# A change to a kernel

A Trainium2 kernel in raw Bass. Each change is traced through the code before it is run; then its result is given, and at the end why.

## The inputs

The reference program's inputs, by name, type and shape:

~~~text
x: float32 [4, 512, 512]
ctx_2048: float32 [4, 512, 512]
mask_1x1xSxS2_fc1: float32 [1, 1, 512, 512]
mask_Bx1xSxS2_ff1: float32 [4, 1, 512, 512]
L0_xattn_ln1_s: float32 [512]
L0_xattn_ln1_b: float32 [512]
L0_xattn_w_qkv: float32 [512, 1536]
L0_xattn_b_qkv: float32 [1536]
L0_xattn_w_ao: float32 [512, 512]
L0_xattn_b_ao: float32 [512]
L0_xattn_ln2_s: float32 [512]
L0_xattn_ln2_b: float32 [512]
L0_xattn_w_q: float32 [512, 512]
L0_xattn_b_q: float32 [512]
L0_xattn_w_kv: float32 [512, 1024]
L0_xattn_b_kv: float32 [1024]
L0_xattn_w_co: float32 [512, 512]
L0_xattn_b_co: float32 [512]
L0_xattn_ln3_s: float32 [512]
L0_xattn_ln3_b: float32 [512]
L0_xattn_w1: float32 [512, 2048]
L0_xattn_b1: float32 [2048]
L0_xattn_w2: float32 [2048, 512]
L0_xattn_b2: float32 [512]
L1_xattn_w_q: float32 [512, 512]
L1_xattn_w_k: float32 [512, 512]
L1_xattn_w_v: float32 [512, 512]
L1_xattn_w_o: float32 [512, 512]
L1_xattn_alpha: float32 []
~~~

## The kernel

This version passes the check below. Parts that the changes do not touch are left out, as marked.

~~~python
from contextlib import ExitStack
import concourse.bass as bass
from concourse import mybir
F32 = mybir.dt.float32
F32R = mybir.dt.float32r
ALU = mybir.AluOpType
ACT = mybir.ActivationFunctionType
P = 128
B, S, H = 4, 512, 512
NH, HD = 16, 32
T = S // P
C = H // P
FF = 4 * H
M = FF // P
GH = P // HD
G = NH // GH
TILES = NH * T
EPS = 1e-5
HI, LO = 0, 1
K, Q = 0, 1
PASSES = ((HI, HI), (LO, HI), (HI, LO))
def wait(eng, sem, value):
    if not isinstance(value, int) or value > 0:
        eng.wait_ge(sem, value)
def hold(dve, sem, value, cell):
    wait(dve, sem, value)
    dve.memset(cell, 0.0)
def over_batch(eng, step):
    step(0)
    with eng.Fori(1, B) as b:
        step(b)
class Place:
    def __init__(self, nc, ctx, phase):
        self.nc, self.ctx, self.phase, self.sems = nc, ctx, phase, []
    def sb(self, name, shape, dt=F32):
        return self.ctx.enter_context(self.nc.sbuf_tensor(f"{self.phase}_{name}", shape, dt))
    def sem(self, name):
        self.sems.append(self.ctx.enter_context(self.nc.semaphore(f"{self.phase}_{name}")))
        return self.sems[-1]
    def clear_sems(self):
        with self.nc.Block() as block:
            @block.sync
            def _(sp):
                for s in self.sems:
                    sp.sem_clear(s)
def chunks(w):
    return w.rearrange("(c p) n -> p c n", p=P)
def tiles(x, b):
    return x[b, :, :].rearrange("(t p) n -> p t n", p=P)
def row(v, n):
    return v.rearrange("(a n) -> a n", a=1).broadcast_to([P, n])
def project_phase(nc, name, ps, ident, x_in, sources, scratch):
# ... lines 53 to 58 left out
    STATS = 2 * T + 1
# ... lines 60 to 101 left out
        def source_of(n):
            return max(s for s in range(ns) if first[s] <= n)
        def following(s, b, ahead):
            if s + 1 < ns:
                return s + 1, b
            return None if ahead is None else (0, ahead)
        def turn_at(s):
            count = first[s + 1] - first[s]
            start = count // 2 if sources[(s + 1) % ns][1] else 0
            return [first[s] + min(count - 1, start + c) for c in range(C)]
        def over_ahead(eng, step):
            step(0, 1)
            with eng.Fori(1, B - 1) as b:
                step(b, b + 1)
            step(B - 1, None)
        @block.sync
        def _(sp):
            for _, norm, _ in sources:
                if norm:
                    sp.dma_start(ln_s[:], norm[0]).then_inc(ln_in, 16)
                    sp.dma_start(ln_b[:], norm[1]).then_inc(ln_in, 16)
            for i, (weights, bias, slot) in enumerate(blocks):
                sp.dma_start(staged[:, i], chunks(weights)).then_inc(w_in[i], 16)
                if slot is not None:
                    sp.dma_start(bcol[:, i, :], bias).then_inc(bias_in, 16)
                else:
                    sp.dma_start(brow[:], row(bias, H)).then_inc(bias_in, 16)
            for s in range(1, ns):
                sp.dma_start(xt[s][:], tiles(sources[s][0], 0)).then_inc(x_in[s], 16)
            def step(b, ahead):
                for n in range(outs):
                    if ahead is not None:
                        for s in range(1, ns):
                            if n == first[s]:
                                if sources[s][1]:
                                    sp.wait_ge(normed, b * T + T)
                                else:
                                    sp.wait_ge(turned[s], b * C + C)
                                sp.dma_start(xt[s][:], tiles(sources[s][0], ahead)).then_inc(x_in[s], 16)
                    wait(sp, ready, b * outs + n + 1)
                    blk, g = divmod(n, G)
                    slot = blocks[blk][2]
                    if slot is not None:
                        to = scratch["heads"][slot, b, g, :, :, :]
                        sp.dma_start(to.rearrange("k p n -> p k n"), out[:, n % 4].bitcast(F32))\
                          .then_inc(stored[n % 4], 16)
                    else:
                        sp.dma_start(scratch["v"][b, :, g, :], out[:, n % 4, 0, :].bitcast(F32))\
                          .then_inc(stored[n % 4], 16)
            over_ahead(sp, step)
            for s in stored:
                sp.wait_ge(s, 16 * B * outs // 4)
        @block.gpsimd
        def _(pool):
            pool.dma_start(xt[0][:], tiles(sources[0][0], 0)).then_inc(x_in[0], 16)
            with pool.Fori(1, B) as b:
                if sources[0][1]:
                    pool.wait_ge(normed, b * T)
                else:
                    pool.wait_ge(turned[0], b * C)
                pool.dma_start(xt[0][:], tiles(sources[0][0], b)).then_inc(x_in[0], 16)
        @block.scalar
        def _(act):
            def root(b):
                act.wait_ge(stat, b * STATS + 2 * T)
                act.activation(std[:], mv[:, :, 1], ACT.Sqrt, bias=eps[:, 0:1]).then_inc(std_done, 1)
            def take(s, b, c):
                wait(act, cut[s], (b - 1) * C + c + 1)
                act.wait_ge(turned[s], b * C + c + 1)
                if sources[s][1]:
                    act.activation(full[s][:, c], turn_bank(c), ACT.Identity, bias=ln_b[:, c:c + 1],
                                   scale=ln_s[:, c:c + 1]).then_inc(full_done[s], 1)
                else:
                    act.activation(full[s][:, c], turn_bank(c), ACT.Copy).then_inc(full_done[s], 1)
            def round_chunk(s, b, c):
                act.wait_ge(full_done[s], b * C + c + 1)
                if c < C - 1:
                    wait(act, chunk_free[s], (b - 1) * (C - 1) + c + 1)
                else:
                    wait(act, made, (b - 1) * outs + first[s + 1])
                act.activation(xT[s][:, HI, c], full[s][:, c], ACT.Copy).then_inc(hi_done[s], 1)
            def step(b, ahead):
                for n in range(outs):
                    s = source_of(n)
                    to_do = following(s, b, ahead)
                    if n == first[s + 1] - 1 and to_do:
                        for c in range(C):
                            if turn_at(s)[c] >= n - 1:
                                take(*to_do, c)
                        for c in range(C):
                            round_chunk(*to_do, c)
                    if n in to_round:
                        blk, g = divmod(n, G)
                        wait(act, stored[n % 4], 16 * (b * (outs // 4) + n // 4))
                        act.wait_ge(made, b * outs + n + 1)
                        act.activation(out[:, n % 4, HI], made_bank(n), ACT.Identity, bias=bcol[:, blk, g:g + 1])\
                           .then_inc(rounded, 1)
                    if to_do:
                        if n == first[s] and sources[to_do[0]][1]:
                            root(to_do[1])
                        if n < first[s + 1] - 1:
                            for c in range(C):
                                if turn_at(s)[c] + 1 == n:
                                    take(*to_do, c)
            act.wait_ge(eps_set, 1)
            if sources[0][1]:
                act.wait_ge(ln_in, 32)
                root(0)
            for c in range(C):
                take(0, 0, c)
            for c in range(C):
                round_chunk(0, 0, c)
            for i in range(nb):
                act.wait_ge(w_in[i], 16)
                act.activation(w[:, i, HI], staged[:, i], ACT.Copy).then_inc(w_hi, 1)
            act.wait_ge(bias_in, 16 * nb)
            act.wait_ge(ln_in, 32)
            over_ahead(act, step)
        @block.vector
        def _(dve):
            def statistics(s, b):
                dve.wait_ge(x_in[s], 16 * b + 16)
                for t in range(T):
                    dve.bn_stats(stats[:, t, :], xt[s][:, t, :]).then_inc(stat, 1)
                hold(dve, stat, b * STATS + T, held[:, 0:1])
                for t in range(T):
                    dve.bn_aggr(mv[:, t, :], stats[:, t, :]).then_inc(stat, 1)
            def normalise(s, b):
                dve.wait_ge(std_done, b + 1)
                dve.reciprocal(rstd[:], std[:]).then_inc(stat, 1)
                dve.wait_ge(stat, b * STATS + STATS)
                wait(dve, turned[s], b * C)
                for t in range(T):
                    dve.tensor_scalar(xh[s][:, t, :], xt[s][:, t, :], mv[:, t, 0:1], rstd[:, t:t + 1],
                                      ALU.subtract, ALU.mult).then_inc(normed, 1)
            def rest_of_chunk(s, b, c):
                dve.wait_ge(hi_done[s], b * C + c + 1)
                dve.tensor_tensor(xT[s][:, LO, c], full[s][:, c], xT[s][:, HI, c].bitcast(F32), ALU.subtract)\
                   .then_inc(cut[s], 1)
            def step(b, ahead):
                for n in range(outs):
                    s = source_of(n)
                    to_do = following(s, b, ahead)
                    if n == first[s + 1] - 1 and to_do:
                        for c in range(C):
                            rest_of_chunk(*to_do, c)
                    if n in to_round:
                        blk, g = divmod(n, G)
                        dve.wait_ge(rounded, b * len(to_round) + to_round.index(n) + 1)
                        dve.scalar_tensor_tensor(out[:, n % 4, LO], made_bank(n), bcol[:, blk, g:g + 1],
                                                 out[:, n % 4, HI].bitcast(F32), ALU.add, ALU.subtract)\
                           .then_inc(ready, 1)
                    else:
                        wait(dve, stored[n % 4], 16 * (b * (outs // 4) + n // 4))
                        dve.wait_ge(made, b * outs + n + 1)
                        dve.tensor_tensor(out[:, n % 4, 0].bitcast(F32), made_bank(n), brow[:], ALU.add)\
                           .then_inc(ready, 1)
                    if to_do and sources[to_do[0]][1]:
                        if n == first[s]:
                            statistics(*to_do)
                        if n == first[s] + 1:
                            normalise(*to_do)
            dve.memset(eps[:], EPS).then_inc(eps_set, 1)
            if sources[0][1]:
                statistics(0, 0)
                normalise(0, 0)
            for c in range(C):
                rest_of_chunk(0, 0, c)
            for i in range(nb):
                dve.wait_ge(w_hi, i + 1)
                dve.tensor_tensor(w[:, i, LO], staged[:, i], w[:, i, HI].bitcast(F32), ALU.subtract)\
                   .then_inc(w_lo, 1)
            dve.wait_ge(bias_in, 16 * nb)
            over_ahead(dve, step)
        @block.tensor
        def _(pe):
            def turn(s, b, c):
                if s > 0:
                    pe.wait_ge(full_done[s - 1], b * C + c + 1)
                else:
                    wait(pe, full_done[ns - 1], (b - 1) * C + c + 1)
                if c == 0:
                    if sources[s][1]:
                        pe.wait_ge(normed, b * T + T)
                    else:
                        pe.wait_ge(x_in[s], 16 * b + 16)
                for t in range(T):
                    mm = pe.transpose(turn_bank(c)[:, t * P:(t + 1) * P], xh[s][:, t, c * P:(c + 1) * P], ident[:])
                mm.then_inc(turned[s], 1)
            def step(b, ahead):
                for n in range(outs):
                    s = source_of(n)
                    to_do = following(s, b, ahead)
                    blk, g = divmod(n, G)
                    part = slice(g * P, (g + 1) * P)
                    if isinstance(b, int) and b == 0 and g == 0:
                        pe.wait_ge(w_lo, blk + 1)
                    wait(pe, ready, b * outs + n - 3)
                    for c in range(C):
                        if n == first[s]:
                            pe.wait_ge(cut[s], b * C + c + 1)
                        for k, (a, m) in enumerate(PASSES):
                            if blocks[blk][2] is not None:
                                lhsT, rhs = w[:, blk, a, c, part], xT[s][:, m, c, :]
                            else:
                                lhsT, rhs = xT[s][:, a, c, part], w[:, blk, m, c, :]
                            mm = pe.matmul(made_bank(n), lhsT, rhs, start=(c == 0 and k == 0),
                                           stop=(c == C - 1 and k == 2))
                        if c == C - 1:
                            mm.then_inc(made, 1)
                        elif n == first[s + 1] - 1:
                            mm.then_inc(chunk_free[s], 1)
                    for c in range(C):
                        if to_do and turn_at(s)[c] == n:
                            turn(*to_do, c)
            for c in range(C):
                turn(0, 0, c)
            over_ahead(pe, step)
        work.close()
        pl.clear_sems()
def attention_phase(nc, name, ps, ident, scratch, q_slot, k_slot, mask, w_o, b_o, x, x_out):
    per_seq_mask = mask.shape[0] == B
    SLOTS = 8
    RING = 8
    BANKS = 2
    TURN_BANKS = 4
    ADD_LAG = 1
    LAG = 5
    TAKE_LAG = LAG - 2
    with ExitStack() as ctx, ExitStack() as work:
        pl = Place(nc, ctx, name)
        qs = pl.sb("qs", [3 * HD, SLOTS, S], F32R)
        ks = pl.sb("ks", [3 * HD, SLOTS, S], F32R)
        v = pl.sb("v", [P, T, H])
        msk = pl.sb("msk", [P, T, S])
        away = pl.sb("away", [P, T, S])
        tile = pl.sb("tile", [P, RING, S])
        least = pl.sb("least", [P, RING])
        held = pl.sb("held", [P, 2])
        rowsum = pl.sb("rowsum", [P, 2, GH, T])
        inv = pl.sb("inv", [P, GH, T])
        spread = pl.sb("spread", [P, T, GH, HD])
        ones = pl.sb("ones", [P, GH, HD])
        scale = pl.sb("scale", [P, S])
        pT = pl.sb("pT", [P, 2, GH, T, S])
        cn = pl.sb("cn", [P, S])
        cT = pl.sb("cT", [P, 2, G, S], F32R)
        w = pl.sb("w", [P, 2, C, H], F32R)
        xt = pl.sb("xt", [P, T, H])
        brow = pl.sb("brow", [P, H])
        xo = pl.sb("xo", [P, 2, H])
        staged = pT[:, 0, :, 0, :]
        w_in, w_hi, w_lo = pl.sem("w_in"), pl.sem("w_hi"), pl.sem("w_lo")
        head_in = [pl.sem(f"head_in{i}") for i in range(SLOTS)]
        v_in, x_in = pl.sem("v_in"), pl.sem("x_in")
        mask_in = [pl.sem(f"mask_in{t}") for t in range(T)]
        away_done = pl.sem("away_done")
        scores = pl.sem("scores")
        masked = pl.sem("masked")
        added = pl.sem("added")
        probs = pl.sem("probs")
        turned = pl.sem("turned")
        taken = pl.sem("taken")
        ones_set = pl.sem("ones_set")
        inv_done = pl.sem("inv_done")
        spread_done = pl.sem("spread_done")
        scale_turned = pl.sem("scale_turned")
        scale_done = pl.sem("scale_done")
        ctx_made = pl.sem("ctx_made")
        ctx_done = pl.sem("ctx_done")
        ctx_hi, ctx_lo = pl.sem("ctx_hi"), pl.sem("ctx_lo")
        with_bias = pl.sem("with_bias")
        out_made = pl.sem("out_made")
        out_ready = pl.sem("out_ready")
        stored = [pl.sem(f"stored{i}") for i in range(2)]
        score_bank = lambda i: ps[:, i % BANKS, :]
        turn_bank = lambda i: ps[:, BANKS + i % TURN_BANKS, :]
        ctx_bank = ps[:, 6, :]
        scale_bank = ps[:, 7, :]
        out_bank = lambda t: ps[:, 7 - t % 2, :]
        block = work.enter_context(nc.Block())
        def over_sequences(eng, step, late):
            step(0, None)
            with eng.Fori(1, B) as b:
                step(b, b - 1)
            for i in range(TILES):
                late(B - 1, i)
        INV_AT = 3
        PV_AT = 7
        SCALE_AT = 8
        CTX_AT = 10
        CUT_AT = 10
        CUT0_AT = 34
        OUT_AT = (16, 19, 26, 30)
        OUT_STEPS = 3
        OUT_TAKE_AT = (18, 21, 29, 33)
        STORE_AT = (12, 12, 14, 15)
        @block.sync
        def _(sp):
            sp.dma_start(staged, chunks(w_o)).then_inc(w_in, 16)
            sp.dma_start(brow[:], row(b_o, H)).then_inc(w_in, 16)
            if not per_seq_mask:
                for t in range(T):
                    sp.dma_start(msk[:, t], mask[0, 0, t * P:(t + 1) * P, :]).then_inc(mask_in[t], 16)
            def late(b, h):
                for t in range(T):
                    if h == STORE_AT[t]:
                        wait(sp, out_ready, b * T + t + 1)
                        sp.dma_start(x_out[b, t * P:(t + 1) * P, :], xo[:, t % 2, :]).then_inc(stored[t % 2], 16)
            def load_mask(b):
                for t in range(T):
                    wait(sp, masked, b * TILES - T + t + 1)
                    sp.dma_start(msk[:, t], mask[b, 0, t * P:(t + 1) * P, :]).then_inc(mask_in[t], 16)
            def step(b, before):
                if per_seq_mask and before is None:
                    load_mask(b)
                for h in range(NH):
                    if per_seq_mask and before is not None and h == SLOTS - 1:
                        load_mask(b)
                    g, j = divmod(h, GH)
                    s, mine = h % SLOTS, slice(j * HD, (j + 1) * HD)
                    wait(sp, scores, b * TILES + (h - SLOTS + 1) * T)
                    q, k = (scratch["heads"][n, b, g, :, mine, :] for n in (q_slot, k_slot))
                    sp.dma_start(qs[0:2 * HD, s].bitcast(F32), q)\
                      .then_inc(head_in[s], 16)
                    sp.dma_start(qs[2 * HD:3 * HD, s].bitcast(F32), q[HI]).then_inc(head_in[s], 16)
                    sp.dma_start(ks[0:HD, s].bitcast(F32), k[HI]).then_inc(head_in[s], 16)
                    sp.dma_start(ks[HD:3 * HD, s].bitcast(F32), k).then_inc(head_in[s], 16)
                    if h == SLOTS - 1:
                        wait(sp, ctx_made, b * G)
                        sp.dma_start(v[:], scratch["v"][b, :, :, :]).then_inc(v_in, 16)
                    if before is not None:
                        late(before, h)
                    if h == NH - 1:
                        wait(sp, out_ready, b * T)
                        sp.dma_start(xt[:], tiles(x, b)).then_inc(x_in, 16)
            over_sequences(sp, step, late)
            for s in stored:
                sp.wait_ge(s, 16 * B * T // 2)
        @block.gpsimd
        def _(pool):
            def spread_group(b, g):
                wait(pool, inv_done, b * G + g + 1)
                wait(pool, scale_turned, b * G + g)
                for t in range(T):
                    pool.tensor_tensor(spread[:, t], inv[:, :, t:t + 1].broadcast_to([P, GH, HD]), ones[:],
                                       ALU.mult).then_inc(spread_done, 1)
            def rest_of_group(b, g):
                wait(pool, ctx_hi, b * G + g + 1)
                pool.tensor_tensor(cT[:, LO, g], cn[:], cT[:, HI, g].bitcast(F32), ALU.subtract).then_inc(ctx_lo, 1)
            def late(b, i):
                if i == 4:
                    spread_group(b, G - 1)
                if i == 8:
                    rest_of_group(b, G - 1)
            def step(b, before):
                if before is not None:
                    late(before, 4)
                    late(before, 8)
                for g in range(G - 1):
                    spread_group(b, g)
                    rest_of_group(b, g)
                wait(pool, x_in, 16 * b + 16)
                for t in range(T):
                    pool.tensor_tensor(xt[:, t, :], xt[:, t, :], brow[:], ALU.add).then_inc(with_bias, 1)
            pool.memset(ones[:], 1.0).then_inc(ones_set, 1)
            pool.wait_ge(ones_set, 1)
            pool.wait_ge(w_in, 32)
            over_sequences(pool, step, late)
        @block.scalar
        def _(act):
            def end_group(b, g, i):
                if i == SCALE_AT:
                    wait(act, scale_turned, b * G + g + 1)
                    wait(act, ctx_done, b * G + g)
                    act.activation(scale[:], scale_bank, ACT.Copy).then_inc(scale_done, 1)
                if i == CUT_AT and g > 0:
                    round_ctx(b, g)
            def round_ctx(b, g):
                wait(act, ctx_done, b * G + g + 1)
                if g == 0:
                    wait(act, out_made, b * T)
                act.activation(cT[:, HI, g], cn[:], ACT.Copy).then_inc(ctx_hi, 1)
            def take(b, n):
                h, t = divmod(n, T)
                g, j = divmod(h, GH)
                if n % (GH * T) == 0:
                    wait(act, ctx_made, b * G + g - 1)
                act.wait_ge(turned, b * TILES + n + 1)
                act.activation(pT[:, g % 2, j, :, t * P:(t + 1) * P],
                               turn_bank(n).rearrange("p (k q) -> p k q", k=T), ACT.Copy).then_inc(taken, 1)
            def late(b, i):
                if i < TAKE_LAG:
                    take(b, TILES - TAKE_LAG + i)
                if i < GH * T:
                    end_group(b, G - 1, i)
            def step(b, before):
                for i in range(TILES):
                    h, t = divmod(i, T)
                    g, j = divmod(h, GH)
                    if t == 0 and j == 0:
                        wait(act, inv_done, b * G + g - 1)
                    act.wait_ge(added, b * TILES + i + 1)
                    act.activation(tile[:, i % RING], tile[:, i % RING], ACT.Exp, scale=-1.0,
                                   bias=least[:, i % RING:i % RING + 1],
                                   accum_out=rowsum[:, g % 2, j, t:t + 1]).then_inc(probs, 1)
                    if before is not None:
                        late(before, i)
                    if i >= TAKE_LAG:
                        take(b, i - TAKE_LAG)
                    if g > 0:
                        end_group(b, g - 1, i % (GH * T))
                    if i == CUT0_AT:
                        round_ctx(b, 0)
            act.wait_ge(w_in, 32)
            act.activation(w[:, HI], staged, ACT.Copy).then_inc(w_hi, 1)
            act.wait_ge(w_lo, 1)
            over_sequences(act, step, late)
        @block.vector
        def _(dve):
            def add(b, n):
                t = n % T
                dve.tensor_tensor_reduce(out=tile[:, n % RING], in0=tile[:, n % RING], in1=away[:, t, :],
                                         scale=1.0, scalar=3.0e38, op0=ALU.add, op1=ALU.min,
                                         accum_out=least[:, n % RING:n % RING + 1]).then_inc(added, 1)
            def end_group(b, g, i):
                if i == INV_AT:
                    wait(dve, probs, b * TILES + (g + 1) * GH * T)
                    wait(dve, spread_done, (b * G + g) * T)
                    dve.reciprocal(inv[:], rowsum[:, g % 2]).then_inc(inv_done, 1)
                if i == CTX_AT:
                    wait(dve, scale_done, b * G + g + 1)
                    wait(dve, ctx_made, b * G + g + 1)
                    wait(dve, ctx_lo, b * G + g)
                    dve.tensor_tensor(cn[:], ctx_bank, scale[:], ALU.mult).then_inc(ctx_done, 1)
            def out_tile(b, t):
                wait(dve, with_bias, b * T + t + 1)
                wait(dve, stored[t % 2], 16 * (b * (T // 2) + t // 2))
                wait(dve, out_made, b * T + t + 1)
                dve.tensor_tensor(xo[:, t % 2], out_bank(t), xt[:, t, :], ALU.add).then_inc(out_ready, 1)
            def late(b, i):
                if i < GH * T:
                    end_group(b, G - 1, i)
                if i in OUT_TAKE_AT:
                    out_tile(b, OUT_TAKE_AT.index(i))
            def last_adds(b):
                hold(dve, masked, b * TILES + TILES, held[:, 0:1])
                for n in range(TILES - ADD_LAG, TILES):
                    add(b, n)
            def make_away(b, t):
                dve.wait_ge(mask_in[t], 16 * b + 16)
                dve.tensor_scalar(away[:, t, :], msk[:, t, :], -10000.0, 10000.0, ALU.mult, ALU.add)\
                   .then_inc(away_done, 1)
            def step(b, before):
                new_mask = per_seq_mask or before is None
                for i in range(TILES):
                    if new_mask and i < T:
                        make_away(b, i)
                    wait(dve, turned, b * TILES + i - RING + 1)
                    wait(dve, scores, b * TILES + i + 1)
                    wait(dve, masked, b * TILES + i - ADD_LAG + 1)
                    if new_mask and ADD_LAG <= i < T + ADD_LAG:
                        dve.wait_ge(away_done, b * T + i - ADD_LAG + 1)
                    dve.scalar_tensor_tensor(tile[:, i % RING], score_bank(i), -float(HD) ** -0.5, msk[:, i % T, :],
                                             ALU.mult, ALU.mult).then_inc(masked, 1)
                    if i >= ADD_LAG:
                        add(b, i - ADD_LAG)
                    elif before is not None:
                        add(before, TILES + i - ADD_LAG)
                    if before is not None:
                        late(before, i)
                    if i >= GH * T:
                        end_group(b, i // (GH * T) - 1, i % (GH * T))
            dve.wait_ge(w_hi, 1)
            dve.tensor_tensor(w[:, LO], staged, w[:, HI].bitcast(F32), ALU.subtract).then_inc(w_lo, 1)
            step(0, None)
            with dve.Fori(1, B) as b:
                step(b, b - 1)
            last_adds(B - 1)
            for i in range(TILES):
                late(B - 1, i)
        @block.tensor
        def _(pe):
            def turn(b, n):
                wait(pe, taken, b * TILES + n - TURN_BANKS + 1)
                wait(pe, probs, b * TILES + n + 1)
                for k in range(T):
                    mm = pe.transpose(turn_bank(n)[:, k * P:(k + 1) * P], tile[:, n % RING, k * P:(k + 1) * P], ident[:])
                mm.then_inc(turned, 1)
            def end_group(b, g, i):
                if i == SCALE_AT:
                    wait(pe, spread_done, (b * G + g + 1) * T)
                    if g < 2:
                        wait(pe, out_ready, (b - 1) * T + (1, 3)[g])
                    for t in range(T):
                        mm = pe.transpose(scale_bank[:, t * P:(t + 1) * P],
                                          spread[:, t].rearrange("p j d -> p (j d)"), ident[:])
                    mm.then_inc(scale_turned, 1)
                if PV_AT <= i < PV_AT + T:
                    k = i - PV_AT
                    if k == 0:
                        if g == 0:
# ... lines 604 to 629 left out
            def late(b, i):
                if i < LAG:
                    turn(b, TILES - LAG + i)
                if i < GH * T:
                    end_group(b, G - 1, i)
                for t in range(T):
                    if OUT_AT[t] <= i < OUT_AT[t] + OUT_STEPS:
                        out_tile(b, t, i - OUT_AT[t])
            def step(b, before):
                for i in range(TILES):
                    h, t = divmod(i, T)
                    s = h % SLOTS
                    if t == 0:
                        use = b * (NH // SLOTS) + h // SLOTS + 1
                        pe.wait_ge(head_in[s], 64 * use)
                    wait(pe, masked, b * TILES + i - BANKS + 1)
                    pe.matmul(score_bank(i), qs[:, s, t * P:(t + 1) * P], ks[:, s, :], start=True, stop=True)\
                      .then_inc(scores, 1)
                    if i >= LAG:
                        turn(b, i - LAG)
                    if before is not None:
                        late(before, i)
                    if i >= GH * T:
                        end_group(b, i // (GH * T) - 1, i % (GH * T))
# ... lines 654 to 656 left out
def mlp_phase(nc, name, ps, ident, x_in, x, norm, w1, b1, w2, b2, x_out):
    STATS = 2 * T + 1
    PAIRS = M // 2
    with ExitStack() as ctx, ExitStack() as work:
# ... lines 661 to 704 left out
        PREPARE_AT = 2
        TURN_AT = 6
        block = work.enter_context(nc.Block())
        def over_ahead(eng, step):
            step(0, 1)
            with eng.Fori(1, B - 1) as b:
                step(b, b + 1)
            step(B - 1, None)
        @block.sync
        def _(sp):
            for to, src in ((ln_s[:], norm[0]), (ln_b[:], norm[1]), (b1c[:], b1), (brow[:], row(b2, H))):
                sp.dma_start(to, src).then_inc(par_in, 16)
            for n in range(2 * PAIRS):
                wait(sp, w_lo, n - 1)
                j = n // 2
                if n % 2 == 0:
                    sp.dma_start(staged_piece(n), chunks(w1[:, j * 2 * P:(j + 1) * 2 * P])).then_inc(staged_in[0], 16)
                else:
                    sp.dma_start(staged[:, 1].rearrange("p (m n) -> p m n", n=H), chunks(w2[j * 2 * P:(j + 1) * 2 * P, :]))\
                      .then_inc(staged_in[1], 16)
            def step(b):
                for t in range(T):
                    sp.wait_ge(out_ready, b * T + t + 1)
                    sp.dma_start(x_out[b, t * P:(t + 1) * P, :], xo[:, t % 2, :]).then_inc(stored[t % 2], 16)
            over_batch(sp, step)
            for s in stored:
                sp.wait_ge(s, 16 * B * T // 2)
        @block.gpsimd
        def _(pool):
            def add_bias(b):
                wait(pool, out_ready, b * T)
                for t in range(T):
                    pool.tensor_tensor(xb[:, t, :], xt[:, t, :], brow[:], ALU.add).then_inc(with_bias, 1)
            def step(b):
                add_bias(b)
                pool.wait_ge(normed, b * T + T)
                pool.wait_ge(with_bias, b * T + T)
                pool.dma_start(xt[:], tiles(x, b + 1)).then_inc(x_in, 16)
                pool.wait_ge(x_in, 16 * b + 32)
            pool.dma_start(xt[:], tiles(x, 0)).then_inc(x_in, 16)
            pool.wait_ge(par_in, 64)
            pool.wait_ge(x_in, 16)
            step(0)
            with pool.Fori(1, B - 1) as b:
                step(b)
            add_bias(B - 1)
        @block.scalar
        def _(act):
            def root(b):
                act.wait_ge(stat, b * STATS + 2 * T)
                act.activation(std[:], mv[:, :, 1], ACT.Sqrt, bias=eps[:, 0:1]).then_inc(std_done, 1)
            def take(b, c):
                wait(act, cut, (b - 1) * C + c + 1)
                act.wait_ge(turned, b * C + c + 1)
                act.activation(full[:, c], turn_bank(c), ACT.Identity, bias=ln_b[:, c:c + 1],
                               scale=ln_s[:, c:c + 1]).then_inc(full_done, 1)
            def round_chunk(b, c):
                act.wait_ge(full_done, b * C + c + 1)
                if c < C - 1:
                    wait(act, chunk_free, (b - 1) * (C - 1) + c + 1)
                else:
                    wait(act, hid_made, b * M)
                act.activation(xT[:, HI, c], full[:, c], ACT.Copy).then_inc(hi_done, 1)
            def round_weights(n):
                act.wait_ge(staged_in[n % 2], 16 * (n // 2 + 1))
                act.activation(piece(n, HI), staged_piece(n), ACT.Copy).then_inc(w_hi, 1)
            def step(b, ahead):
                for m in range(M):
                    if isinstance(b, int) and b == 0:
                        for n in range(m + 4, m + 5):
                            if n < 2 * PAIRS:
                                round_weights(n)
                    if m == M - 1 and ahead is not None:
                        for c in range(C):
                            round_chunk(ahead, c)
                    n = b * M + m
                    wait(act, gel_cut, n - 1)
                    act.wait_ge(hid_made, n + 1)
                    act.activation(gel[:, m % 2], hid_bank(m), ACT.Gelu_apprx_tanh, bias=b1c[:, m:m + 1])\
                       .then_inc(gel_done, 1)
                    if ahead is not None:
                        if m == PREPARE_AT:
                            root(ahead)
                        if TURN_AT < m <= TURN_AT + C:
                            take(ahead, m - TURN_AT - 1)
            act.wait_ge(par_in, 64)
            act.wait_ge(eps_set, 1)
            root(0)
            for c in range(C):
                take(0, c)
            for c in range(C):
                round_chunk(0, c)
            for n in range(4):
                round_weights(n)
            over_ahead(act, step)
        @block.vector
        def _(dve):
            def statistics(b):
                dve.wait_ge(x_in, 16 * b + 16)
                for t in range(T):
                    dve.bn_stats(stats[:, t, :], xt[:, t, :]).then_inc(stat, 1)
                hold(dve, stat, b * STATS + T, held[:, 0:1])
                for t in range(T):
                    dve.bn_aggr(mv[:, t, :], stats[:, t, :]).then_inc(stat, 1)
            def normalise(b):
                dve.wait_ge(std_done, b + 1)
                dve.reciprocal(rstd[:], std[:]).then_inc(stat, 1)
                dve.wait_ge(stat, b * STATS + STATS)
                wait(dve, turned, b * C)
                for t in range(T):
                    dve.tensor_scalar(xh[:, t, :], xt[:, t, :], mv[:, t, 0:1], rstd[:, t:t + 1],
                                      ALU.subtract, ALU.mult).then_inc(normed, 1)
            def rest_of_chunk(b, c):
                dve.wait_ge(hi_done, b * C + c + 1)
                dve.tensor_tensor(xT[:, LO, c], full[:, c], xT[:, HI, c].bitcast(F32), ALU.subtract)\
                   .then_inc(cut, 1)
            def rest_of_weights(n):
                dve.wait_ge(w_hi, n + 1)
                dve.tensor_tensor(piece(n, LO), staged_piece(n), piece(n, HI).bitcast(F32), ALU.subtract)\
                   .then_inc(w_lo, 1)
            def step(b, ahead):
                for m in range(M):
                    if isinstance(b, int) and b == 0:
                        for n in range(m + 4, m + 5):
                            if n < 2 * PAIRS:
                                rest_of_weights(n)
                    if m == M - 1 and ahead is not None:
                        for c in range(C):
                            rest_of_chunk(ahead, c)
                    n = b * M + m
                    if m >= 2:
                        dve.wait_ge(hid_used, b * (M - 1) + m - 1)
                    dve.wait_ge(gel_done, n + 1)
                    dve.tensor_copy(hT[:, m % 2, HI], gel[:, m % 2]).then_inc(gel_hi, 1)
                    dve.wait_ge(gel_hi, n + 1)
                    dve.tensor_tensor(hT[:, m % 2, LO], gel[:, m % 2], hT[:, m % 2, HI].bitcast(F32), ALU.subtract)\
                       .then_inc(gel_cut, 1)
                    if ahead is not None:
                        if m == PREPARE_AT:
                            statistics(ahead)
                        if m == PREPARE_AT + 1:
                            normalise(ahead)
                dve.wait_ge(with_bias, b * T + T)
                for t in range(T):
                    wait(dve, stored[t % 2], 16 * (b * (T // 2) + t // 2))
                    dve.wait_ge(tile_made, b * T + t + 1)
                    dve.tensor_tensor(xo[:, t % 2], out_bank(t), xb[:, t, :], ALU.add).then_inc(out_ready, 1)
            dve.memset(eps[:], EPS).then_inc(eps_set, 1)
            statistics(0)
            normalise(0)
            for c in range(C):
                rest_of_chunk(0, c)
            for n in range(4):
                rest_of_weights(n)
            over_ahead(dve, step)
        @block.tensor
        def _(pe):
            def turn(b, c):
                if c < 2:
                    wait(pe, full_done, (b - 1) * C + C - 1 + c)
                else:
                    pe.wait_ge(full_done, b * C + c - 1)
                if c == 0:
                    pe.wait_ge(normed, b * T + T)
                for t in range(T):
                    mm = pe.transpose(turn_bank(c)[:, t * P:(t + 1) * P], xh[:, t, c * P:(c + 1) * P], ident[:])
                mm.then_inc(turned, 1)
            def step(b, ahead):
                for m in range(M + 2):
                    if m < M:
                        if isinstance(b, int) and b == 0 and m % 2 == 0:
                            pe.wait_ge(w_lo, m + 1)
                        wait(pe, gel_done, b * M + m - 1)
                        for c in range(C):
                            if m == 0:
                                pe.wait_ge(cut, b * C + c + 1)
                            for n, (a, r) in enumerate(PASSES):
                                mm = pe.matmul(hid_bank(m), w1s[:, a, c, m * P:(m + 1) * P], xT[:, r, c, :],
                                               start=(c == 0 and n == 0), stop=(c == C - 1 and n == 2))
                            if c == C - 1:
                                mm.then_inc(hid_made, 1)
                            elif m == M - 1:
                                mm.then_inc(chunk_free, 1)
                    k = m - 2
                    if k >= 0:
                        if isinstance(b, int) and b == 0 and k % 2 == 0:
                            pe.wait_ge(w_lo, k + 2)
                        pe.wait_ge(gel_cut, b * M + k + 1)
                        for t in range(T):
                            if k == 0:
                                wait(pe, out_ready, (b - 1) * T + t + 1)
                            for n, (a, r) in enumerate(PASSES):
                                mm = pe.matmul(out_bank(t), hT[:, k % 2, a, t * P:(t + 1) * P], w2s[:, r, k, :],
                                               start=(k == 0 and n == 0), stop=(k == M - 1 and n == 2))
                            if k == M - 1:
                                mm.then_inc(tile_made, 1)
                        if k < M - 1:
                            mm.then_inc(hid_used, 1)
                    if ahead is not None and TURN_AT <= m < TURN_AT + C:
                        turn(ahead, m - TURN_AT)
            for c in range(C):
                turn(0, c)
            over_ahead(pe, step)
        work.close()
        pl.clear_sems()
def last_phase(nc, name, ps, ident, e_in, x, enc, w_q, w_k, w_v, w_o, alpha, x_out):
    with ExitStack() as ctx, ExitStack() as work:
# ... lines 912 to 949 left out
        N = 2 * C
        KQ, WOT, VO = range(3)
# ... lines 952 to 956 left out
        def over_ahead(eng, step):
            step(0, 1)
            with eng.Fori(1, B - 1) as b:
                step(b, b + 1)
            step(B - 1, None)
        @block.sync
        def _(sp):
            sp.dma_start(wk[:], chunks(w_k)).then_inc(kq_in, 16)
            sp.dma_start(wq[:], chunks(w_q)).then_inc(kq_in, 16)
            sp.dma_start(xt[:, 0], tiles(x, 0)).then_inc(x_in, 16)
            sp.dma_start(wo[:], chunks(w_o)).then_inc(vo_in, 16)
            sp.dma_start(wv[:], chunks(w_v)).then_inc(vo_in, 16)
            sp.dma_start(al[:], alpha.rearrange("(a n) -> a n", a=1).broadcast_to([P, 1])).then_inc(vo_in, 16)
            def step(b, ahead):
                if ahead is not None:
                    sp.wait_ge(turned, ahead * N)
                    sp.wait_ge(x_kept, ahead)
                    sp.dma_start(xt[:, 0], tiles(x, ahead)).then_inc(x_in, 16)
                for t in range(T):
                    sp.wait_ge(out_ready, b * T + t + 1)
                    sp.dma_start(x_out[b, t * P:(t + 1) * P, :], xo[:, t % 2, :]).then_inc(stored[t % 2], 16)
            over_ahead(sp, step)
            for s in stored:
                sp.wait_ge(s, 16 * B * T // 2)
        @block.gpsimd
        def _(pool):
            pool.dma_start(xt[:, 1], tiles(enc, 0)).then_inc(e_in, 16)
            with pool.Fori(1, B) as b:
                pool.wait_ge(turned, b * N - C)
                pool.dma_start(xt[:, 1], tiles(enc, b)).then_inc(e_in, 16)
        @block.scalar
        def _(act):
            def round_turned(b, n):
                act.wait_ge(turned, b * N + n + 1)
                if n == 0:
                    wait(act, made, b * N)
                if n == C:
                    wait(act, scores, b * T)
                act.activation(xT[:, 1 - n // C, HI, n % C], turn_bank(n), ACT.Copy).then_inc(turn_hi, 1)
            def round_made(b, n):
                act.wait_ge(made, b * N + n + 1)
                if n == 0:
                    wait(act, scores, b * T)
                if n == C:
                    wait(act, delta, b * T)
                to = gT[:, HI, n, :] if n < C else u[:, HI, n - C, :]
                act.activation(to, bank4(n), ACT.Copy).then_inc(made_hi, 1)
            def keep(b):
                act.wait_ge(x_in, 16 * b + 16)
                wait(act, out_ready, b * T)
                act.activation(kept[:], xt[:, 0], ACT.Copy).then_inc(x_kept, 1)
            def round_probs(b, t):
                wait(act, delta, b * T + t - 1)
                act.wait_ge(p_turned, b * T + t + 1)
                act.activation(pT[:, t % 2, HI].rearrange("p k q -> p (k q)"), p_bank(t), ACT.Copy).then_inc(p_hi, 1)
            def prepare(b):
                for n in range(N):
                    round_made(b, n)
                keep(b)
            def step(b, ahead):
                for t in range(T):
                    act.wait_ge(least_done, b * T + t + 1)
                    if t == 0:
                        wait(act, inv_done, b)
                    act.activation(sc[:, t], sc[:, t], ACT.Exp, scale=-1.0, bias=least[:, t:t + 1],
                                   accum_out=rowsum[:, t:t + 1]).then_inc(probs, 1)
                for t in range(T):
                    round_probs(b, t)
                    if ahead is not None:
                        round_turned(ahead, t)
                if ahead is not None:
                    for c in range(C):
                        round_turned(ahead, C + c)
                    prepare(ahead)
            for n in range(C):
                round_turned(0, n)
            for n in range(3 * C):
                i, c = divmod(n, C)
                if n == C:
                    for k in range(C):
                        round_turned(0, C + k)
                act.wait_ge(pre_made, n + 1)
                to = woT[:, c, :] if i == WOT else (kq if i == KQ else vo)[:, HI, c, :]
                act.activation(to, bank4(n), ACT.Copy).then_inc(pre_hi, 1)
            prepare(0)
            over_ahead(act, step)
        @block.vector
        def _(dve):
            def rest_of_turned(b, n):
                which = 1 - n // C
                dve.wait_ge(turn_hi, b * N + n + 1)
                dve.tensor_tensor(xT[:, which, LO, n % C], turn_bank(n), xT[:, which, HI, n % C].bitcast(F32),
                                  ALU.subtract).then_inc(cut, 1)
            def rest_of_made(b, n):
                dve.wait_ge(made_hi, b * N + n + 1)
                to = gT[:, :, n, :] if n < C else u[:, :, n - C, :]
                dve.tensor_tensor(to[:, LO], bank4(n), to[:, HI].bitcast(F32), ALU.subtract).then_inc(made_cut, 1)
            def rest_of_probs(b, t):
                dve.wait_ge(p_hi, b * T + t + 1)
                dve.tensor_tensor(pT[:, t % 2, LO].rearrange("p k q -> p (k q)"), p_bank(t),
                                  pT[:, t % 2, HI].rearrange("p k q -> p (k q)").bitcast(F32),
                                  ALU.subtract).then_inc(p_cut, 1)
            def output(b, t):
                if t == 0:
                    dve.wait_ge(by_done, b + 1)
                    dve.wait_ge(x_kept, b + 1)
                wait(dve, stored[t % 2], 16 * (b * (T // 2) + t // 2))
                dve.wait_ge(delta, b * T + t + 1)
                dve.scalar_tensor_tensor(xo[:, t % 2], bank4(t), by[:, t:t + 1], kept[:, t, :],
                                         ALU.mult, ALU.add).then_inc(out_ready, 1)
            def step(b, ahead):
                for t in range(T):
                    dve.wait_ge(scores, b * T + t + 1)
                    wait(dve, p_turned, (b - 1) * T + t + 1)
                    dve.tensor_scalar(sc[:, t], score_bank(t), -float(H) ** -0.5, None, ALU.mult, ALU.min,
                                      accum_out=least[:, t:t + 1]).then_inc(least_done, 1)
                for t in range(T):
                    rest_of_probs(b, t)
                    if ahead is not None:
                        rest_of_turned(ahead, t)
                    if t == 1:
                        dve.wait_ge(probs, b * T + T)
                        dve.reciprocal(inv[:], rowsum[:]).then_inc(inv_done, 1)
                        dve.wait_ge(inv_done, b + 1)
                        dve.tensor_scalar(by[:], inv[:], al[:, 0:1], None, ALU.mult).then_inc(by_done, 1)
                    if t >= 2:
                        output(b, t - 2)
                for t in range(2, T):
                    if ahead is not None:
                        rest_of_turned(ahead, C + t - 2)
                    output(b, t)
                if ahead is not None:
                    for n in range(C + T - 2, N):
                        rest_of_turned(ahead, n)
                    for n in range(N):
                        rest_of_made(ahead, n)
# ... lines 1093 to 1121 left out
            def product(bank, stationary, moving):
                n = 0
                for c in range(C):
                    for a, r in PASSES:
                        mm = pe.matmul(bank, stationary(a, c), moving(r, c), start=(n == 0), stop=(n == 3 * C - 1))
                        n += 1
                return mm
# ... lines 1129 to 1143 left out
            def turn_probs(b, t):
                pe.wait_ge(probs, b * T + t + 1)
                wait(pe, p_cut, b * T + t - 1)
                for k in range(T):
                    mm = pe.transpose(p_bank(t)[:, k * P:(k + 1) * P], sc[:, t, k * P:(k + 1) * P], ident[:])
                mm.then_inc(p_turned, 1)
            def weigh(b, t):
                pe.wait_ge(made_cut, b * N + C + T)
                pe.wait_ge(p_cut, b * T + t + 1)
                product(bank4(t), lambda a, c: pT[:, t % 2, a, c, :], lambda r, c: u[:, r, c, :]).then_inc(delta, 1)
            def step(b, ahead):
                pe.wait_ge(cut, b * N + N)
                pe.wait_ge(made_cut, b * N + C)
                for t in range(T):
                    if t >= 2:
                        pe.wait_ge(least_done, b * T + t - 1)
                    part = slice(t * P, (t + 1) * P)
                    product(score_bank(t), lambda a, c: xT[:, 0, a, c, part], lambda r, c: gT[:, r, c, :])\
                        .then_inc(scores, 1)
                for t in range(T + 2):
                    if t < T:
                        turn_probs(b, t)
                        if ahead is not None:
                            turn(ahead, t)
                    if 1 <= t <= T:
                        weigh(b, t - 1)
                    if ahead is not None and t >= T - 1:
                        turn(ahead, C + t - T + 1)
                if ahead is not None:
                    turn(ahead, N - 1)
                    for n in range(N):
                        make(ahead, n)
# ... lines 1176 to 1203 left out
def layer_and_cross_attention_kernel(nc, a, out):
    with ExitStack() as ctx:
        scratch = {
            "heads": nc.dram_tensor("heads", [2, B, G, 2, P, S], F32, kind="Internal").ap(),
            "v": nc.dram_tensor("v_scratch", [B, P, T, H], F32, kind="Internal").ap(),
        }
        x1 = nc.dram_tensor("x1", [B, S, H], F32, kind="Internal").ap()
        x2 = nc.dram_tensor("x2", [B, S, H], F32, kind="Internal").ap()
        x3 = nc.dram_tensor("x3", [B, S, H], F32, kind="Internal").ap()
        ps = ctx.enter_context(nc.psum_tensor("ps", [P, 8, S], F32))
        ident = ctx.enter_context(nc.sbuf_tensor("ident", [P, P], F32))
        zeroed = ctx.enter_context(nc.semaphore("zeroed"))
        ident_set = ctx.enter_context(nc.semaphore("ident_set"))
        x_in = {n: ctx.enter_context(nc.semaphore(f"{n}_x_in")) for n in ("self_qkv", "cross_kvq", "mlp", "last")}
        with nc.Block() as block:
            @block.gpsimd
            def _(pool):
                nc.gpsimd.memset(ident[:], 0.0).then_inc(zeroed, 1)
                pool.wait_ge(zeroed, 1)
                nc.gpsimd.affine_select(out=ident[:], in_=ident[:], compare_op=ALU.not_equal, fill=1.0, base=0,
                                        pattern=[[-1, P]], channel_multiplier=1).then_inc(ident_set, 1)
                pool.wait_ge(ident_set, 1)
# ... lines 1226 to 1247 left out
_INS = ["x", "ctx_2048", "mask_1x1xSxS2_fc1", "mask_Bx1xSxS2_ff1", "L0_xattn_ln1_s", "L0_xattn_ln1_b",
# ... lines 1249 to 1252 left out
_COLUMNS = ["L0_xattn_ln1_s", "L0_xattn_ln1_b", "L0_xattn_b_qkv", "L0_xattn_ln2_s", "L0_xattn_ln2_b",
            "L0_xattn_b_q", "L0_xattn_b_kv", "L0_xattn_ln3_s", "L0_xattn_ln3_b", "L0_xattn_b1"]
def kernel(**inputs):
# ... lines 1256 to 1263 left out
    for name, a in given.items():
        a = _np.ascontiguousarray(a)
        arrays[f"in_{name}"] = a
        args[name] = nc.dram_tensor(f"in_{name}", a.shape, _mybir.dt.from_np(a.dtype), kind="ExternalInput").ap()
    out = nc.dram_tensor("out_0", (B, S, H), F32, kind="ExternalOutput").ap()
# ... lines 1269 to 1272 left out
~~~

## The check

Each version is built for the chip and then run in the instruction-level simulator with its race detector on. The run must end, and the outputs must be finite and agree with the reference within bounds. A version can fail by a data race, a semaphore race, a deadlock, NaN or inf, wrong values, a read of memory that it has not written, or a refusal by the build. The simulator fills memory that was never written with NaN and refuses most reads of bytes that still belong to an earlier tile.

## Change 1, to the kernel above

~~~diff
--- before.py
+++ after.py
@@ -326,8 +326,8 @@
     BANKS = 2
     TURN_BANKS = 4
     ADD_LAG = 1
-    LAG = 5
-    TAKE_LAG = LAG - 2
+    LAG = 6
+    TAKE_LAG = LAG - 3
     with ExitStack() as ctx, ExitStack() as work:
         pl = Place(nc, ctx, name)
         qs = pl.sb("qs", [3 * HD, SLOTS, S], F32R)
@@ -387,14 +387,14 @@
             for i in range(TILES):
                 late(B - 1, i)
         INV_AT = 3
-        PV_AT = 7
+        PV_AT = 8
         SCALE_AT = 8
-        CTX_AT = 10
-        CUT_AT = 10
+        CTX_AT = 11
+        CUT_AT = 11
         CUT0_AT = 34
-        OUT_AT = (16, 19, 26, 30)
+        OUT_AT = (15, 18, 26, 30)
         OUT_STEPS = 3
-        OUT_TAKE_AT = (18, 21, 29, 33)
+        OUT_TAKE_AT = (17, 20, 29, 33)
         STORE_AT = (12, 12, 14, 15)
         @block.sync
         def _(sp):
~~~

### Trace

1. The diff, hunk by hunk.
 - Hunk 1: `LAG` 5 to 6, `TAKE_LAG = LAG - 3`, so it stays 3. It shifts when PE's `turn` runs relative to the scores (`tile` ring, turn banks 2 to 5; `turned`, `taken`, `probs`).
 - Hunk 2: `PV_AT` 7 to 8 (ctx bank 6, `ctx_made`). `CTX_AT` 10 to 11 (DVE, `ctx_done`). `CUT_AT` 10 to 11 (Activation, `ctx_hi`). `OUT_AT` becomes (15, 18, 26, 30), with tiles 2 and 3 unmoved. `OUT_TAKE_AT` becomes (17, 20, 29, 33). Out banks are 7, 6, 7, 6.
 - `SCALE_AT`, `CUT0_AT`, `OUT_STEPS` and `STORE_AT` are kept.

2. `LAG` against the tile ring: does a slot get overwritten before its turn?
 - DVE step i runs `wait(dve, turned, b * TILES + i - RING + 1)`, so slot i % 8 waits for turn i-8.
 - PE turns i-8 at its step i-2. That step needs `masked` up to tile i-4 for its scores, and `probs` of tile i-8.
 - For i = 8: PE step 6 does turn(0), which needs exp(0); that needs add(0) at DVE step 1. For i = 63: turn 55 at PE step 61.
 - The wait holds the slot and no cycle appears, since this wait of DVE step i reaches older steps only.

3. `LAG` at the sequence seam.
 - `late` runs `turn(b, TILES - LAG + i)` for i < 6, so turns 58 to 63 are made at steps 0 to 5 of the next sequence. In `step`, `if i >= LAG: turn(b, i - LAG)` starts turn 0 at step 6. Every turn occurs once and in order.
 - Activation's `late` takes 61 to 63 at steps 0 to 2. Take 61 at Activation step 0 needs turn 61, made at PE step 3. That step's score waits for `masked` of tile 1, from DVE step 1, which needs `turned` only through tile 57 of the old sequence. This closes.

4. The resulting skew between Activation and PE.
 - Activation step i does exp(i), then `take(b, i - TAKE_LAG)`, which is take(i-3), then `end_group`. Take(i-3) runs `act.wait_ge(turned, b * TILES + n + 1)` with n = i-3.
 - PE makes turn n at step n+6 = i+3. With the old `LAG` it was step i+2.
 - So nothing after the take in Activation step i can run until PE has reached the turn inside its step i+3. PE may wait in step j, after its own turn, on the tail of Activation step j-3 at the latest.

5. Product and context with the new skew.
 - The last take of a group is at Activation's local step 2, which needs PE local step 5. PE starts the products at local 8, which is later. The wait at `k == 0` lies in the left-out part of `end_group`.
 - DVE at local 11 waits for `scale_done`, whose copy is at Activation local 8 after a take that needs PE local 11's turn. It also waits for `ctx_made`, whose last product is at PE local 8 + 3 = 11.
 - PE step 11 needs only tile 9 masked, which DVE issued earlier. No cycle.

6. Rounding and the first output tiles.
 - `round_ctx` at Activation local 11 follows a take that needs PE local 14. Output tile 0 starts at PE step 15, after that turn, so group 3's high part can arrive, and the pool's low part follows from `ctx_hi`.
 - Tile 0 ends at PE step 17 and DVE takes it at 17. Tile 1 runs 18 to 20 and is taken at 20. Group 0 of the new sequence reuses bank 7 at step 24, with `wait(pe, out_ready, (b - 1) * T + (1, 3)[g])`. These orders close.

7. Output tile 2, whose start stays at 26: is bank 7 free by then?
 - `out_bank(2)` is `ps[:, 7, :]`, the same as `scale_bank`. In sequence b = 1, PE step 24 is `end_group(b, 0, 8)`, and it transposes `spread` into bank 7.
 - The reader is Activation's `act.activation(scale[:], scale_bank, ACT.Copy).then_inc(scale_done, 1)`, at i = 24 (24 % 16 = 8 = `SCALE_AT`, g - 1 = 0).
 - In Activation step 24 that copy stands after `take(b, 21)`, which waits for `turned` >= b*64 + 22.
 - With `LAG = 6`, PE makes turn 21 at step 27. At step 26 it makes turn 20, then calls `late(before, 26)`, which enters `out_tile(before, 2, 0)`.
 - So the scale copy cannot have run when PE enters output tile 2 at step 26.

8. Which way does that fail?
 - The body of `out_tile` is left out, so its wait line is not visible. What must order the bank is deducible from the printed lines of the passing version.
 - There, Activation step 24's take(21) needed PE step 26's turn(21), which comes just before `late(before, 26)`. The copy could run exactly then, while PE waited.
 - PE's printed waits up to that point were `probs` through exp 21, `taken` through take 17 (Activation step 20), `masked` through tile 24, and `spread_done`, `out_ready` and `head_in` through step 24. None implies the copy in Activation step 24.
 - PE cannot safely overwrite bank 7 without a further wait, and the Trainium skill's PSUM page says software must guard a bank by semaphore because the hardware does not arbitrate. A passing version therefore needs `out_tile` to wait for that copy.
 - A wait on group 0's `ctx_done` instead would have needed product 3 at old PE step 26's `end_group`, which follows `late`, and so would have hung already. `scale_done` is what fits.

9. The cycle in the changed code.
 - PE step 26 of b = 1 waits for `scale_done` of group 0. Activation's copy sits behind take(21). Take(21) waits for turn 21. Turn 21 is in PE step 27, behind the waiting PE instruction.
 - Activation's queue is strict FIFO and the semaphore waits stand in program order, so nothing passes the take. No schedule breaks this.
 - DVE then stalls as well, at step 28, since scores 28 never come.

10. Remaining places.
 - Output tile 3 at 30 uses bank 6. Group 0's context multiply is at DVE step 27, needing PE step 27, so 30 leaves room.
 - `CUT0_AT` 34 needs PE step 37, well past tile 3's end at 32.
 - The tail after the loop runs `late` with no interleaved step: turns go out at i = 0 to 5, and the scale work at 8 follows them. It adds nothing.
 - No buffer grows and no operand changes.

11. Weighing.
 - The certain fault is the cycle at PE step 26 in the second sequence of the first attention phase. `LAG` moved turn 21 one step later, while `OUT_AT[2]` stayed at 26.
 - If the unseen body had no such wait, bank 7 would be overwritten before its read, a race; the passing version argues against that.
 - The forecast is a deadlock.

Verdict before the run: it deadlocks (chance of passing: 4 in 100).

### Result

The version deadlocked.

~~~text
DeadlockException: Deadlock detected!
simulate(): machine quiescent with 7 timeline(s) still parked — deadlock:
  Core 0: PE waits for ACT, ACT waits for PE.
  The program has branches, so an instruction said to be still to come may never run.
  Core 0: PE is stuck at I-4468 (EventSemaphore, just before kernel.py:626): self_att_scale_done (Sem157) is 4 and must be >= 5. ACT I-2198 (Activation, kernel.py:477) adds 1 on each pass of its loop, and ACT is stuck in that loop at I-2300; 4 more instructions would add to it.
  Core 0: ACT is stuck at I-2300 (Activation, kernel.py:491): self_att_turned (Sem151) is 85 and must be >= 86. PE I-4088 (Matmult, kernel.py:589) adds 1 on each pass of its loop, and PE is stuck in that loop at I-4468; 69 more instructions would add to it.
  Core 0: PL is stuck at I-1802 (TensorTensor, kernel.py:451): self_att_ctx_hi (Sem160) is 4 and must be >= 5. ACT I-2218 (Activation, kernel.py:484) adds 1 on each pass of its loop, and ACT is stuck in that loop at I-2300; 4 more instructions would add to it.
  Core 0: SP is stuck at I-14572 (FusedRegOps, just before kernel.py:425): self_att_scores (Sem147) is 91 and must be >= 92. PE I-4074 (Matmult, kernel.py:646) adds 1 on each pass of its loop, and PE is stuck in that loop at I-4468; 63 more instructions would add to it.
  Core 0: DVE is stuck at I-3177 (EventSemaphore, just before kernel.py:565): self_att_scores (Sem147) is 91 and must be >= 92. PE I-4074 (Matmult, kernel.py:646) adds 1 on each pass of its loop, and PE is stuck in that loop at I-4468; 63 more instruc
~~~

## Trying a fix

Step 9 found this cycle. PE's `self_att_scale_done` 4, needing 5, is group 0's scale copy in b = 1; ACT's `self_att_turned` 85, needing 86 = 64 + 22, is `take(b, 21)`. Output tile 2 must start after turn 21, at PE step 27.

~~~diff
--- before.py
+++ after.py
@@ -393,5 +393,5 @@
         CUT_AT = 11
         CUT0_AT = 34
-        OUT_AT = (15, 18, 26, 30)
+        OUT_AT = (15, 18, 27, 30)
         OUT_STEPS = 3
         OUT_TAKE_AT = (17, 20, 29, 33)
~~~

PE step 27 makes turn 21 before `late` enters tile 2, so take 21 and the scale copy can finish. Tile 2 fills steps 27 to 29, ahead of tile 3 at 30. DVE's take at 29 stays: PE step 29 needs masks only through tile 27, and tile 0 already has that spacing. The product of group 0 still ends at step 27. The remaining risk is a second fault resting on left-out waits in `out_tile` or `end_group`. Chance of passing: 92 in 100.

The patched version passed the check.

The passed run confirms that starting output tile 2 at PE step 27 removes the cycle; the patched version was not run on a chip. It cures the fault and keeps every other line of the change. It gives up one step between tile 2's start and DVE's take at 29, and the free step before tile 3 at 30. The run does not show which other spacings would pass. No other printed place needs mending.

## Why change 1 failed

The rule, from the code, is that the producer of an awaited count must not stand behind that wait, neither directly nor through the waits of other engines. With `LAG = 5`, turn 21 stood in PE step 26, ahead of `late`, which protected the start of tile 2. A chip would hang too: each engine has one in-order instruction stream with semaphore waits, and the PE reorder window only pulls weight loads ahead.

The trace in hindsight. Step 7 decided it, and steps 8 and 9 turned it into the cycle that the message names. Step 8 rested on the left-out body of `out_tile`; it inferred a `scale_done` wait from what the passing version needs. The message settles that doubt, and with it the alternative of a bank race.

Step 9 is false in "DVE then stalls as well, at step 28, since scores 28 never come". The message has 91 scores against 92 wanted, and 92 = 64 + 28 is the wait of DVE step 27, for tile 27.

Step 6 is false for group 3 in "`round_ctx` at Activation local 11 follows a take that needs PE local 14": group 3 is ended in Activation's `late`, which stands before the take of its step, so the last take ahead of it is take 7, whose turn is at PE step 13. Its conclusion that tile 0 at step 15 comes after that turn still holds. Step 5 has the same slip for group 3 in "after a take that needs PE local 11's turn": the last take ahead of that group's scale copy is take 4, whose turn is at PE step 10. Its conclusion of no cycle there holds too.

Of step 10's places, output tile 3 and the tail were not reached by the failing run, and its `CUT0_AT` rounding ran only in b = 0, where no output tiles run. The patched version ran to the end and passed with all of them.

To carry over. When a lag between two engines' pipelines grows by a step, recompute for every cross-engine wait tied to a fixed step which work the awaited engine must finish first, and check that the waiting engine issues its part before that wait.
